# Subtract and exp over two score groups per instruction, with a shorter exp lead, in a raw-Bass GroupNorm and attention kernel

A Trainium2 kernel in raw Bass, reviewed for correctness before it was run.

## The reference

~~~python
import numpy as np
import jax
import jax.numpy as jnp
def _softmax(x, axis=-1):
    return jax.nn.softmax(x, axis=axis)
def _gelu(x):
    return jax.nn.gelu(x, approximate=True)
def _silu(x):
    return jax.nn.silu(x)
def _sigmoid(x):
    return jax.nn.sigmoid(x)
def _layernorm(x, axis=-1, eps=1e-5):
    m = jnp.mean(x, axis=axis, keepdims=True)
    v = jnp.var(x, axis=axis, keepdims=True)
    return (x - m) / jnp.sqrt(v + eps)
def _scatter_add(tgt, idx, src, axis=0):
    return tgt.at[idx].add(src)
def _segment_sum(src, seg, n):
    return jax.ops.segment_sum(src, seg, n)
kernel_name = 'mk_conv_preact_d1_conv_nchw256_61aab5'
def setup_inputs(seed: int = 0):
    np.random.seed(seed)
    _w = jnp.asarray
    def _rec_inputs():
        import jax
        import jax.numpy as jnp
        _gk = jax.random.key(seed)
        x = -0.0002928 + 1 * jax.random.normal(jax.random.fold_in(_gk, 1), (4, 256, 64, 64), jnp.float32)
        return x
    x = _rec_inputs()
    def _L0_conv_setup():
        import jax, jax.numpy as jnp
        import numpy as np
        B, C, H, W = (4, 256, 64, 64)
        CQ = C // 4
        key = jax.random.key(seed)
        k1, k2, k3, k4, k5 = jax.random.split(key, 5)
        x = jax.random.normal(k1, (B, C, H, W), dtype=jnp.float32)
        Wq = jax.random.normal(k2, (CQ, C), dtype=jnp.float32) * (1.0 / np.sqrt(C))
        Wk = jax.random.normal(k3, (CQ, C), dtype=jnp.float32) * (1.0 / np.sqrt(C))
        Wv = jax.random.normal(k4, (C, C), dtype=jnp.float32) * (1.0 / np.sqrt(C))
        gamma = jax.random.normal(k5, (1,), dtype=jnp.float32)
        return {'x': x, 'Wq': Wq, 'Wk': Wk, 'Wv': Wv, 'gamma': gamma}
    _L0_conv_all = _L0_conv_setup()
    _L0_conv_in = {k: v for k, v in _L0_conv_all.items() if k in ('Wq', 'Wk', 'Wv', 'gamma', )}
    del _L0_conv_all
    return {
        "x": x,
        "L0_conv_Wq": _L0_conv_in["Wq"],
        "L0_conv_Wk": _L0_conv_in["Wk"],
        "L0_conv_Wv": _L0_conv_in["Wv"],
        "L0_conv_gamma": _L0_conv_in["gamma"],
    }
def reference(x, L0_conv_Wq, L0_conv_Wk, L0_conv_Wv, L0_conv_gamma):
    import jax
    import jax.numpy as jnp
    def _L0_conv_ref(x, Wq, Wk, Wv, gamma):
        import jax, jax.numpy as jnp
        import numpy as np
        B, C, H, W = (4, 256, 64, 64)
        CQ = C // 4
        size = x.shape
        xf = x.reshape(size[0], size[1], -1)
        f = jnp.einsum('qc,bcn->bqn', Wq, xf)
        g = jnp.einsum('qc,bcn->bqn', Wk, xf)
        h = jnp.einsum('vc,bcn->bvn', Wv, xf)
        scores = jnp.einsum('bqn,bqm->bnm', f, g)
        beta = jax.nn.softmax(scores, axis=1)
        o = jnp.einsum('bvn,bnm->bvm', h, beta)
        out = gamma[0] * o + xf
        return out.reshape(size)
    def _gn(v, G=32, eps=1e-5):
        B_, C_, H_, W_ = v.shape
        g = v.reshape(B_, G, C_ // G, H_, W_)
        m = jnp.mean(g, axis=(2, 3, 4), keepdims=True)
        s = jnp.var(g, axis=(2, 3, 4), keepdims=True)
        return ((g - m) / jnp.sqrt(s + eps)).reshape(v.shape)
    def _ln_c(v, eps=1e-6):
        m = jnp.mean(v, axis=1, keepdims=True)
        s = jnp.var(v, axis=1, keepdims=True)
        return (v - m) / jnp.sqrt(s + eps)
    def _ln_t(v, eps=1e-5):
        m = jnp.mean(v, axis=-1, keepdims=True)
        s = jnp.var(v, axis=-1, keepdims=True)
        return (v - m) / jnp.sqrt(s + eps)
    def _to_tokens(v):
        B_, C_, H_, W_ = v.shape
        return v.reshape(B_, C_, H_ * W_).transpose(0, 2, 1)
    def _from_tokens(t, like):
        B_, C_, H_, W_ = like.shape
        return t.transpose(0, 2, 1).reshape(B_, C_, H_, W_)
    x = x + _L0_conv_ref(_gn(x), L0_conv_Wq, L0_conv_Wk, L0_conv_Wv, L0_conv_gamma)
    return x
_drawn_inputs = setup_inputs
def setup_inputs(seed=0):
    import zlib
    import numpy as np
    out = dict(_drawn_inputs(seed))
    spreads = {}
    factors = {}
    for name, (base, spread) in spreads.items():
        noise = np.random.default_rng([zlib.crc32(name.encode()), seed]).standard_normal(out[name].shape)
        drawn = base * np.exp(spread * noise) if base else spread * noise
        out[name] = jnp.asarray(drawn.astype(out[name].dtype))
    for name, factor in factors.items():
        out[name] = (out[name] * factor).astype(out[name].dtype)
    return out
~~~

## The kernel before

This version passed the check below.

~~~python
import concourse.bass as bass
from concourse import mybir
from contextlib import ExitStack
def groupnorm_attention(nc, x, wqT, wkT, wvT, gamma, out):
    f32, f16, i32 = mybir.dt.float32, mybir.dt.float16, mybir.dt.int32
    ALU, ACT, AX = mybir.AluOpType, mybir.ActivationFunctionType, mybir.AxisListType
    BATCH, C, N = x.shape
    P = 128
    H = C // P
    CQ = wqT.shape[1]
    M = 256
    CPB = N // M
    K = BATCH * CPB
    T = N // P
    GT = 4
    G = T // GT
    GW = GT * M
    MB2 = M // P
    RING = 4
    FGW = 512
    NFG = N // FGW
    NPC = 4
    PC = N // NPC
    VW = 528
    VL0 = 264
    GN = 8
    NG = 32 // GN
    QP = 32
    NQ = P // QP
    NB = M // QP
    CONSTS = 3 + 1 + 2 * NQ - 1
    EPS = 1e-5
    SHIFT = 8.0
    RSQRT_GUESS = 0x5F3759DF
    COEF = 23
    SUB_LEAD = 4
    EXP_LEAD = 3
    FG_FIRST = CPB - 3
    OB = 3
    STAT_FIRST = 1
    COEFS_AT = 5
    NORM_FIRST = 7
    assert 2 * CQ == P and C == H * P and G == NFG == 8 and MB2 == 2 and CPB == 16
    MID, END = 0, 1
    FG_AT = {place: i for i, place in enumerate(
        [(FG_FIRST, g, END) for g in range(7)] + [(FG_FIRST + 1, 0, END)])}
    V_AT = {place: i for i, place in enumerate([(CPB - 1, g, END) for g in range(7)])}
    V_LATE = {place: len(V_AT) + i for i, place in enumerate(
        [(0, 0, END), (0, 1, MID), (0, 1, END), (0, 2, END), (0, 3, MID), (0, 3, END), (0, 4, END),
         (0, 5, MID), (0, 5, END)])}
    NV = 2 * G
    assert len(FG_AT) == NFG and len(V_AT) + len(V_LATE) == NV
    xv = x.rearrange("b (h p) n -> b p h n", p=P)
    ov = out.rearrange("b (h p) n -> b p h n", p=P)
    with ExitStack() as ctx:
        def sb(name, shape, dt):
            return ctx.enter_context(nc.sbuf_tensor(name, shape, dt))
        def sem(name):
            return ctx.enter_context(nc.semaphore(name))
        F1 = sb("F1", [P, N], f16)
        GG = sb("GG", [P, 2, N], f16)
        G1, GL = GG[:, 0, :], GG[:, 1, :]
        V = sb("V", [P, T * VW], f16)
        XH = sb("XH", [P, H, N], f16)
        XL = sb("XL", [P, H, N], f16)
        wqkh = sb("wqkh", [P, H, P + CQ], f16)
        wqkl = sb("wqkl", [P, H, P + CQ], f16)
        wvh = sb("wvh", [P, H, C], f16)
        wvl = sb("wvl", [P, H, C], f16)
        gam = sb("gam", [P, 1], f32)
        ident = sb("ident", [P, P], f32)
        SC = sb("SC", [P, 2 * T * M], f32)
        x0 = SC[:, T * M:2 * T * M].rearrange("p (h n) -> p h n", h=H)
        wqk = SC[:, 0:H * (P + CQ)].rearrange("p (h q) -> p h q", h=H)
        wv = SC[:, H * (P + CQ):H * (P + CQ + C)].rearrange("p (h v) -> p h v", h=H)
        PH = sb("PH", [P, RING, GW], f16)
        PL = sb("PL", [P, RING, GW], f16)
        OSB = sb("OSB", [P, MB2, C], f32)
        OT = sb("OT", [P, H, MB2, NQ, QP], f32)
        ATT = sb("ATT", [P, H, MB2, NQ, QP], f32)
        RES = sb("RES", [P, 2, H, M], f32)
        xin = sb("xin", [P, H, PC], f32)
        xres = sb("xres", [P, H, M], f32)
        XM = sb("XM", [P, GW], f32)
        MT = sb("MT", [P, GW], f32)
        mxs = sb("mxs", [P, NQ, NB], f32)
        mxc = sb("mxc", [P, NB], f32)
        place = sb("place", [P, NQ, NB], f32)
        alike = sb("alike", [P, P], f32)
        rden = sb("rden", [P, MB2], f32)
        stats = sb("stats", [P, H, NPC * 2, 6], f32)
        mv = sb("mv", [P, H, 2], f32)
        cm = sb("cm", [P, 32], f32)
        cv = sb("cv", [P, 32], f32)
        tm = sb("tm", [P, NG, GN], f32)
        tv = sb("tv", [P, NG, GN], f32)
        gvar = sb("gvar", [P, NG], f32)
        gt = sb("gt", [P, NG], f32)
        bm = sb("bm", [P, NG, GN], f32)
        br = sb("br", [P, NG, GN], f32)
        nmean = sb("nmean", [P, 32], f32)
        nrstd = sb("nrstd", [P, 32], f32)
        rscale = sb("rscale", [P, 2, H], f32)
        rbias = sb("rbias", [P, 2, H], f32)
        O = ctx.enter_context(nc.psum_tensor("O", [P, OB, 512], f32))
        S = ctx.enter_context(nc.psum_tensor("S", [P, 2, GW], f32))
        MB = ctx.enter_context(nc.psum_tensor("MB", [P, 512], f32))
        mxq = MB[:, M:M + NB]
        gmean = MB[:, M + 32:M + 32 + NG]
        gr = MB[:, M + 64:M + 64 + NG]
        gd = MB[:, M + 96:M + 96 + 32].rearrange("p (a b) -> p a b", a=NG)
        gd2 = MB[:, M + 128:M + 128 + 32].rearrange("p (a b) -> p a b", a=NG)
        w_in = sem("w_in")
        x0_in = [sem(f"x0_in{i}") for i in range(NPC)]
        xin_in = sem("xin_in")
        xres_in = sem("xres_in")
        out_stored = [sem("out_stored0"), sem("out_stored1")]
        consts = sem("consts")
        places = sem("places")
        w_split = sem("w_split")
        w_hi = sem("w_hi")
        xin_read = sem("xin_read")
        x0_measured = sem("x0_measured")
        coef_step = sem("coef_step")
        coefs_ready = sem("coefs_ready")
        res_coefs = sem("res_coefs")
        xn_ready = sem("xn_ready")
        xh_ready = sem("xh_ready")
        xl_ready = [sem("xl_ready0"), sem("xl_ready1")]
        fg_ready = sem("fg_ready")
        fg_hi = sem("fg_hi")
        fg_done = sem("fg_done")
        g_in = [sem(f"g_in{i}") for i in range(NFG)]
        v_ready = sem("v_ready")
        v_hi = sem("v_hi")
        v_done = sem("v_done")
        s_ready = sem("s_ready")
        s_stored = sem("s_stored")
        s_maxed = sem("s_maxed")
        mx_turned = sem("mx_turned")
        mxq_ready = sem("mxq_ready")
        mxs_ready = sem("mxs_ready")
        mx_shared = sem("mx_shared")
        mxc_ready = sem("mxc_ready")
        mb_ready = sem("mb_ready")
        sub_ready = sem("sub_ready")
        exp_done = sem("exp_done")
        pl_ready = sem("pl_ready")
        weighed = sem("weighed")
        rden_ready = sem("rden_ready")
        osb_ready = sem("osb_ready")
        ot_ready = sem("ot_ready")
        osb_turned = sem("osb_turned")
        att_in = [sem(f"att_in{i}") for i in range(NQ)]
        res_ready = sem("res_ready")
        out_ready = sem("out_ready")
        last_ready = sem("last_ready")
        block = ctx.enter_context(nc.Block())
        def sc(s):
            k, g = divmod(s, G)
            first = (k % 2) * T * M + g * GW
            return SC[:, first:first + GW]
        def piece(p):
            return slice(p * PC, (p + 1) * PC)
        def halves(u):
            top, bottom = slice(0, CQ), slice(CQ, P)
            return (bottom, top) if u % 2 else (top, bottom)
        def bank(k, m):
            return O[:, (MB2 * k + m) % OB, :]
        def spare(k):
            return O[:, (MB2 * k + 2) % OB, :]
        def next_v(k, g, at):
            b, j = divmod(k, CPB)
            if (j, g, at) in V_AT and b + 1 < BATCH:
                return (b + 1) * NV + V_AT[j, g, at]
            if (j, g, at) in V_LATE and b > 0:
                return b * NV + V_LATE[j, g, at]
            return None
        def next_fg(k, g, at):
            b, j = divmod(k, CPB)
            if (j, g, at) in FG_AT and b + 1 < BATCH:
                return (b + 1) * NFG + FG_AT[j, g, at]
            return None
        @block.sync
        def _(sp):
            for q in range(NPC):
                sp.dma_start(x0[:, :, piece(q)], xv[0, :, :, piece(q)]).then_inc(x0_in[q], 16)
            sp.dma_start(wqk[:, :, 0:CQ], wqT.rearrange("(h p) q -> p h q", p=P)).then_inc(w_in, 16)
            sp.dma_start(wqk[:, :, CQ:P], wkT.rearrange("(h p) q -> p h q", p=P)).then_inc(w_in, 16)
            sp.dma_start(wqk[:, :, P:P + CQ], wqT.rearrange("(h p) q -> p h q", p=P)).then_inc(w_in, 16)
            sp.dma_start(wv[:, :, :], wvT.rearrange("(h p) v -> p h v", p=P)).then_inc(w_in, 16)
            sp.dma_start(gam[:, :], gamma).then_inc(w_in, 16)
            def residual_input(k):
                b, j = divmod(k, CPB)
                sp.dma_start(xres[:, :, :], xv[b, :, :, j * M:(j + 1) * M]).then_inc(xres_in, 16)
            def store(k):
                b, j = divmod(k, CPB)
                if k == K - 1:
                    sp.wait_ge(last_ready, 1)
                else:
                    sp.wait_ge(out_ready, k + 1)
                sp.dma_start(ov[b, :, :, j * M:(j + 1) * M], RES[:, k % 2, :, :]).then_inc(out_stored[k % 2], 16)
            def regroup(k):
                sp.wait_ge(osb_turned, k + 1)
                if k > 0:
                    sp.wait_ge(out_ready, k)
                for q in range(NQ):
                    for i in range(NQ):
                        sp.dma_start(ATT[q * QP:(q + 1) * QP, :, :, i, :],
                                     OT[i * QP:(i + 1) * QP, :, :, q, :]).then_inc(att_in[q], 16)
            def load(b, p):
                sp.dma_start(xin[:, :, :], xv[b, :, :, piece(p)]).then_inc(xin_in, 16)
            def double_g(u):
                f, g = halves(u)
                n = slice(u % NFG * FGW, (u % NFG + 1) * FGW)
                sp.wait_ge(fg_done, u + 1)
                sp.dma_start(GG[f, :, n], GG[g, :, n]).then_inc(g_in[u % NFG], 16)
            residual_input(0)
            for u in range(NFG):
                double_g(u)
            for k in range(K):
                b, j = divmod(k, CPB)
                if k > 0:
                    regroup(k - 1)
                    store(k - 1)
                if k + 1 < K:
                    sp.wait_ge(res_ready, k + 1)
                    residual_input(k + 1)
                if b + 1 < BATCH:
                    p = j - STAT_FIRST + 1
                    if 0 <= p < NPC:
                        if p > 0:
                            sp.wait_ge(xin_read, b * NPC + p)
                        elif b > 0:
                            sp.wait_ge(xl_ready[1], NPC * (b + 1))
                            sp.wait_ge(xl_ready[0], NPC * (b + 1))
                        load(b + 1, p)
                    p = j - NORM_FIRST + 1
                    if j == STAT_FIRST + NPC - 1:
                        sp.wait_ge(xin_read, (b + 1) * NPC)
                        load(b + 1, 0)
                    elif 0 < p < NPC:
                        sp.wait_ge(xl_ready[1], NPC * (b + 1) + p)
                        load(b + 1, p)
                    for place, i in FG_AT.items():
                        if place[0] == j:
                            double_g((b + 1) * NFG + i)
            store(K - 1)
            for parity in range(2):
                sp.wait_ge(out_stored[parity], 16 * K // 2)
        @block.gpsimd
        def _(pool):
            pool.memset(V[:, :].rearrange("p (t w) -> p t w", w=VW)[:, :, C:C + 1], 1.0).then_inc(consts, 1)
            pool.memset(ident[:, :], 0.0).then_inc(consts, 1)
            pool.wait_ge(consts, 2)
            pool.affine_select(out=ident[:, :], in_=ident[:, :], compare_op=ALU.not_equal, fill=1.0,
                               base=0, pattern=[[-1, P]], channel_multiplier=1).then_inc(consts, 1)
            pool.memset(alike[:, :], 0.0).then_inc(consts, 1)
            for i, shift in enumerate(range(QP - P, P, QP)):
                pool.wait_ge(consts, 4 + i)
                pool.affine_select(out=alike[:, :], in_=alike[:, :], compare_op=ALU.not_equal, fill=1.0,
                                   base=shift, pattern=[[-1, P]], channel_multiplier=1).then_inc(consts, 1)
            for q in range(NPC):
                pool.wait_ge(xh_ready, 2 * q + 2)
                pool.tensor_tensor(XL[:, 1, piece(q)], x0[:, 1, piece(q)], XH[:, 1, piece(q)],
                                   ALU.subtract).then_inc(xl_ready[1], 1)
            def low_weights(s):
                pool.wait_ge(exp_done, s + 1)
                pool.tensor_tensor(PL[:, s % RING, :], sc(s), PH[:, s % RING, :], ALU.subtract).then_inc(pl_ready, 1)
            def residual(k):
                b = k // CPB
                pool.wait_ge(res_coefs, b + 1)
                pool.wait_ge(xres_in, 16 * (k + 1))
                if k >= 2:
                    pool.wait_ge(out_stored[k % 2], 16 * (k // 2))
                for h in range(H):
                    r = pool.tensor_scalar(RES[:, k % 2, h, :], xres[:, h, :], rscale[:, b % 2, h:h + 1],
                                           rbias[:, b % 2, h:h + 1], ALU.mult, ALU.add)
                r.then_inc(res_ready, 1)
            def add_attention(k):
                for q in range(NQ):
                    pool.wait_ge(att_in[q], 16 * NQ * (k + 1))
                pool.wait_ge(res_ready, k + 1)
                flat = "p h m q n -> p (h m q n)"
                r = RES[:, k % 2, :, :].rearrange("p h n -> p (h n)")
                pool.tensor_tensor(r, r, ATT[:, :, :, :, :].rearrange(flat), ALU.add).then_inc(out_ready, 1)
            def low_input(b, p):
                for h in range(H):
                    pool.wait_ge(xh_ready, 2 * (NPC * b + p) + h + 1)
                    pool.tensor_tensor(XL[:, h, piece(p)], xin[:, h, :], XH[:, h, piece(p)],
                                       ALU.subtract).then_inc(xl_ready[h], 1)
            for s in range(EXP_LEAD):
                low_weights(s)
            for n in range(K * G):
                k, g = divmod(n, G)
                b, j = divmod(k, CPB)
                if n + EXP_LEAD < K * G:
                    low_weights(n + EXP_LEAD)
                if g == 4:
                    residual(k)
                if g == 5 and k > 0:
                    add_attention(k - 1)
                if g == 6 and b + 1 < BATCH and NORM_FIRST <= j < NORM_FIRST + NPC:
                    low_input(b + 1, j - NORM_FIRST)
        @block.tensor
        def _(pe):
            mm = nc.tensor.matmul
            def project_fg(u, o):
                b, i = divmod(u, NFG)
                for h in range(H):
                    pe.wait_ge(xl_ready[h], b * NPC + i // 2 + 1)
                n = slice(i * FGW, (i + 1) * FGW)
                w = slice(i % 2 * CQ, i % 2 * CQ + P)
                for h in range(H):
                    mm(o, wqkh[:, h, w], XH[:, h, n], start=h == 0, stop=False)
                    mm(o, wqkl[:, h, w], XH[:, h, n], start=False, stop=False)
                    m = mm(o, wqkh[:, h, w], XL[:, h, n], start=False, stop=h == H - 1)
                m.then_inc(fg_ready, 1)
            def project_v(u, bank):
                for i in range(2):
                    t = u % NV * 2 + i
                    o = bank[:, i * C:(i + 1) * C]
                    for h in range(H):
                        xh, xl = XH[:, h, t * P:(t + 1) * P], XL[:, h, t * P:(t + 1) * P]
                        mm(o, xh, wvh[:, h, :], start=h == 0, stop=False)
                        mm(o, xh, wvl[:, h, :], start=False, stop=False)
                        m = mm(o, xl, wvh[:, h, :], start=False, stop=h == H - 1)
                m.then_inc(v_ready, 1)
            def scores(q):
                k, g = divmod(q, G)
                cols = slice((k % CPB) * M, (k % CPB + 1) * M)
                def rows(a, i):
                    t = (g + a) * GT + i
                    return slice(t * P, (t + 1) * P)
                def to(a, i):
                    return S[:, a, i * M:(i + 1) * M]
                for a in range(2):
                    if q > 0:
                        pe.wait_ge(s_maxed, q)
                        pe.wait_ge(s_stored, q - 1 + a)
                    for i in (0, 2):
                        mm(to(a, i), F1[:, rows(a, i)], G1[:, cols], start=True, stop=False)
                for i in (0, 2, 1, 3):
                    for a, half in enumerate((slice(0, CQ), slice(CQ, P))):
                        mm(to(a, i), F1[half, rows(a, i)], GL[half, cols], start=i % 2 == 1, stop=i % 2 == 0)
                for a in range(2):
                    for i in (1, 3):
                        m = mm(to(a, i), F1[:, rows(a, i)], G1[:, cols], start=False, stop=True)
                    m.then_inc(s_ready, 1)
            def weigh(n, m):
                k, g = divmod(n, G)
                o = bank(k, m)
                for i in range(GT):
                    t = g * GT + i
                    vh = V[:, t * VW:t * VW + C + 1]
                    vl = V[:, t * VW + VL0:t * VW + VL0 + C]
                    cols = slice(i * M + m * P, i * M + (m + 1) * P)
                    mm(o[:, 0:C + 1], PH[:, n % RING, cols], vh, start=t == 0, stop=False)
                    mm(o[:, 0:C], PH[:, n % RING, cols], vl, start=False, stop=False)
                    w = mm(o[:, 0:C + 1], PL[:, n % RING, cols], vh, start=False, stop=t == T - 1)
                if m == MB2 - 1:
                    w.then_inc(weighed, 1)
            def share_maxima(c, o):
                pe.wait_ge(mxs_ready, c + 1)
                mm(o[:, 0:NQ * NB], alike[:, :], mxs[:, :, :].rearrange("p i j -> p (i j)"),
                   start=True, stop=True).then_inc(mx_shared, 1)
            def turn_output(k):
                pe.wait_ge(osb_ready, MB2 * (k + 1))
                for h in range(H):
                    for m in range(MB2):
                        r = nc.tensor.transpose(spare(k)[:, h * M + m * P:h * M + (m + 1) * P],
                                                OSB[:, m, h * P:(h + 1) * P], ident[:, :])
                r.then_inc(ot_ready, 1)
            pe.wait_ge(consts, CONSTS)
            pe.wait_ge(w_split, 2)
            for i in range(NFG):
                if i >= OB:
                    pe.wait_ge(fg_done, i - OB + 1)
                project_fg(i, O[:, i % OB, :])
                if i % 2 == 1 and i >= 3:
                    pe.wait_ge(fg_done, i - 1)
                    if i == 3:
                        pe.wait_ge(g_in[0], 16)
                    scores((i // 2 - 1) * 2)
            pe.wait_ge(fg_done, NFG)
            scores(G - 2)
            for u in range(NV):
                if u >= 2:
                    pe.wait_ge(v_done, u - 1)
                project_v(u, O[:, u % 2, :])
                if u % 2 == 1 and u < G:
                    scores(G + u - 1)
                if u == 8:
                    share_maxima(0, O[:, 2, :])
            def extra(k, g, at):
                u = next_fg(k, g, at)
                if u is not None:
                    pe.wait_ge(osb_ready, MB2 * k)
                    pe.wait_ge(fg_done, u)
                    project_fg(u, spare(k))
                u = next_v(k, g, at)
                if u is not None:
                    pe.wait_ge(osb_ready, MB2 * k)
                    pe.wait_ge(v_done, u)
                    project_v(u, spare(k))
            for n in range(K * G):
                k, g = divmod(n, G)
                b, j = divmod(k, CPB)
                if g % 2 == 0 and k + 2 < K:
                    nb, i = divmod(k + 2, CPB)
                    if i == 0:
                        pe.wait_ge(fg_done, nb * NFG + g + 2)
                    if g == 0 and i % 2 == 0:
                        pe.wait_ge(g_in[i // 2], 16 * (nb + 1))
                    if g == 4:
                        pe.wait_ge(mxc_ready, k + 2)
                    scores(n + 2 * G)
                pe.wait_ge(pl_ready, n + 1)
                if g == 0:
                    if k == 0:
                        pe.wait_ge(mxc_ready, 1)
                    if j == FG_FIRST + 1 and b + 1 < BATCH:
                        pe.wait_ge(fg_done, (b + 1) * NFG + 7)
                    if j == FG_FIRST + 2 and b + 1 < BATCH:
                        pe.wait_ge(fg_done, (b + 2) * NFG)
                if j == 0:
                    pe.wait_ge(v_done, b * NV + max(2 * g + 2, len(V_AT)) if b else NV)
                if g == 0 and j == 1:
                    pe.wait_ge(v_done, (b + 1) * NV)
                weigh(n, 0)
                extra(k, g, MID)
                if g == 3 and k + 1 < K:
                    read = min(n + 2 * G + 1, K * G)
                    pe.wait_ge(s_stored, read)
                    pe.wait_ge(s_maxed, read)
                    share_maxima(k + 1, S[:, 0, :])
                if g == 0 and k > 0:
                    pe.wait_ge(osb_ready, MB2 * (k - 1) + 1)
                weigh(n, 1)
                extra(k, g, END)
            turn_output(K - 1)
        @block.scalar
        def _(act):
            def store(q):
                act.wait_ge(s_ready, q + 1)
                if q % 2 == 1:
                    act.wait_ge(s_maxed, q)
                if q >= 2 * G:
                    act.wait_ge(pl_ready, q - 2 * G + 1)
                nc.scalar.activation(sc(q), S[:, q % 2, :], ACT.Copy).then_inc(s_stored, 1)
            def exps(s):
                act.wait_ge(sub_ready, s + 1)
                if s >= RING:
                    act.wait_ge(weighed, s - RING + 1)
                nc.scalar.activation(PH[:, s % RING, :], sc(s), ACT.Exp, bias=SHIFT)
                nc.scalar.activation(sc(s), sc(s), ACT.Exp, bias=SHIFT).then_inc(exp_done, 1)
            def round_fg(u, o):
                f, g = halves(u)
                n = slice(u % NFG * FGW, (u % NFG + 1) * FGW)
                act.wait_ge(fg_ready, u + 1)
                nc.scalar.copy(F1[f, n], o[f, :])
                nc.scalar.copy(G1[g, n], o[g, :]).then_inc(fg_hi, 1)
            def round_v(u, o):
                first = u % NV * 2 * VW
                vh = V[:, first:first + 2 * VW].rearrange("p (t w) -> p t w", w=VW)[:, :, 0:C]
                act.wait_ge(v_ready, u + 1)
                nc.scalar.copy(vh, o.rearrange("p (t c) -> p t c", c=C)).then_inc(v_hi, 1)
            def extra(k, g, at):
                u = next_fg(k, g, at)
                if u is not None:
                    round_fg(u, spare(k))
                u = next_v(k, g, at)
                if u is not None:
                    round_v(u, spare(k))
            act.wait_ge(w_in, 80)
            nc.scalar.copy(wqkh[:, :, :], wqk[:, :, :])
            nc.scalar.copy(wvh[:, :, :], wv[:, :, :]).then_inc(w_hi, 1)
            for q in range(NPC):
                for h in range(H):
                    act.wait_ge(xn_ready, H * q + h + 1)
                    nc.scalar.copy(XH[:, h, piece(q)], x0[:, h, piece(q)]).then_inc(xh_ready, 1)
            for i in range(NFG):
                round_fg(i, O[:, i % OB, :])
                if i % 2 == 1 and i >= 3:
                    if i == 3:
                        for h in range(H):
                            act.wait_ge(xl_ready[h], NPC)
                    store(i - 3)
                    store(i - 2)
            store(G - 2)
            store(G - 1)
            for u in range(NV):
                round_v(u, O[:, u % 2, :])
                if u % 2 == 1 and u < G:
                    store(G + u - 1)
                    store(G + u)
            for s in range(EXP_LEAD):
                exps(s)
            for n in range(K * G):
                k, g = divmod(n, G)
                b, j = divmod(k, CPB)
                if n + EXP_LEAD < K * G:
                    exps(n + EXP_LEAD)
                if g % 2 == 0 and k + 2 < K:
                    store(n + 2 * G)
                    store(n + 2 * G + 1)
                extra(k, g, MID)
                extra(k, g, END)
                if g in (4, 6) and b + 1 < BATCH and NORM_FIRST <= j < NORM_FIRST + NPC:
                    p, h = j - NORM_FIRST, g // 2 - 2
                    act.wait_ge(xn_ready, H * ((b + 1) * NPC + p) + h + 1)
                    nc.scalar.copy(XH[:, h, piece(p)], xin[:, h, :]).then_inc(xh_ready, 1)
        @block.vector
        def _(dve):
            ve = nc.vector
            def stepper(n, before):
                done = [n * COEF + before]
                def step(ins):
                    done[0] += 1
                    ins.then_inc(coef_step, 1)
                    dve.wait_ge(coef_step, done[0])
                return step
            def group_means(n):
                step = stepper(n, 0)
                for h in range(H):
                    last = ve.bn_aggr(mv[:, h, :], stats[:, h, :, :].rearrange("p a b -> p (a b)"))
                step(last)
                ve.tensor_copy(cm[:, 0:H], mv[:, :, 0])
                step(ve.tensor_copy(cv[:, 0:H], mv[:, :, 1]))
                flat = "p a b -> p (a b)"
                ve.transpose(tm[:, :, :].rearrange(flat), cm[:, :])
                step(ve.transpose(tv[:, :, :].rearrange(flat), cv[:, :]))
                step(ve.tensor_reduce(gmean, tm[:, :, :], axis=AX.X, op=ALU.add))
                step(ve.tensor_scalar(gmean, gmean, 1.0 / GN, None, ALU.mult))
            def group_variances(n):
                step = stepper(n, 5)
                spread = gmean.unsqueeze(2).to_broadcast([P, NG, GN])
                ve.tensor_copy(bm[:, :, :], spread)
                step(ve.tensor_tensor(gd, tm[:, :, :], spread, ALU.subtract))
                step(ve.tensor_copy(tm[:, :, :], gd))
                step(ve.tensor_tensor(gd2, tm[:, :, :], gd, ALU.mult))
                step(ve.tensor_tensor(tv[:, :, :], tv[:, :, :], gd2, ALU.add))
                step(ve.tensor_reduce(gvar[:, :], tv[:, :, :], axis=AX.X, op=ALU.add))
                step(ve.tensor_scalar(gvar[:, :], gvar[:, :], 1.0 / GN, EPS, ALU.mult, ALU.add))
            def newton(step):
                step(ve.tensor_tensor(gt[:, :], gvar[:, :], gr, ALU.mult))
                step(ve.scalar_tensor_tensor(gt[:, :], gt[:, :], -0.5, gr, ALU.mult, ALU.mult))
                step(ve.scalar_tensor_tensor(gr, gt[:, :], 1.5, gr, ALU.add, ALU.mult))
            def guess_roots(n):
                step = stepper(n, 11)
                step(ve.tensor_scalar(gt[:, :].bitcast(i32), gvar[:, :].bitcast(i32), 1, None,
                                      ALU.logical_shift_right))
                step(ve.tensor_scalar(gr.bitcast(i32), gt[:, :].bitcast(i32), -1.0, float(RSQRT_GUESS),
                                      ALU.mult, ALU.add))
                newton(step)
            def finish_roots(n):
                step = stepper(n, 16)
                newton(step)
                newton(step)
            def spread_coefficients(n):
                step = stepper(n, 22)
                flat = "p a b -> p (a b)"
                ve.transpose(nmean[:, :], bm[:, :, :].rearrange(flat))
                step(ve.tensor_copy(br[:, :, :], gr.unsqueeze(2).to_broadcast([P, NG, GN])))
                ve.transpose(nrstd[:, :], br[:, :, :].rearrange(flat)).then_inc(coefs_ready, 1)
                dve.wait_ge(coefs_ready, n + 1)
                ve.tensor_scalar(rscale[:, n % 2, :], nrstd[:, 0:H], 1.0, None, ALU.add)
                ve.scalar_tensor_tensor(rbias[:, n % 2, :], nmean[:, 0:H], -1.0, nrstd[:, 0:H],
                                        ALU.mult, ALU.mult).then_inc(res_coefs, 1)
            def normalise(buf, h):
                return ve.tensor_scalar(buf, buf, nmean[:, h:h + 1], nrstd[:, h:h + 1], ALU.subtract, ALU.mult)
            def maximum(q):
                c, g = divmod(q, G)
                scores = S[:, q % 2, :]
                dve.wait_ge(s_ready, q + 1)
                if g == 0:
                    return
                if g == 1:
                    dve.wait_ge(s_stored, q)
                    if c > 0:
                        dve.wait_ge(mx_turned, c)
                    ve.tensor_tensor(XM[:, :], scores, sc(q - 1), ALU.max).then_inc(s_maxed, 2)
                    return
                if q % 2 == 0:
                    dve.wait_ge(s_stored, q + 1)
                dve.wait_ge(s_maxed, q + 1 if q % 2 == 0 else q - 1)
                ve.tensor_tensor(XM[:, :], scores, XM[:, :], ALU.max).then_inc(s_maxed, 1)
            def turn_maxima(c):
                dve.wait_ge(s_maxed, G * (c + 1))
                if c > 0:
                    dve.wait_ge(mxq_ready, c)
                ve.transpose(MT[:, :], XM[:, :]).then_inc(mx_turned, 1)
            def quadrant_maxima(c):
                dve.wait_ge(mx_turned, c + 1)
                ve.tensor_reduce(mxq, MT[:, :].rearrange("p (i j n) -> p j i n", i=GT, j=NB), axis=AX.XY,
                                 op=ALU.max).then_inc(mxq_ready, 1)
                dve.wait_ge(mxq_ready, c + 1)
                if c == 0:
                    dve.wait_ge(places, 2)
                else:
                    dve.wait_ge(mx_shared, c)
                ve.tensor_tensor(mxs[:, :, :], place[:, :, :], mxq.unsqueeze(1).to_broadcast([P, NQ, NB]),
                                 ALU.mult).then_inc(mxs_ready, 1)
            def column_maxima(c, o):
                dve.wait_ge(mx_shared, c + 1)
                if c > 0:
                    dve.wait_ge(mb_ready, c)
                ve.tensor_reduce(mxc[:, :], o[:, 0:NQ * NB].rearrange("p (i j) -> p j i", i=NQ), axis=AX.X,
                                 op=ALU.max).then_inc(mxc_ready, 1)
            def spread_maxima(c):
                dve.wait_ge(mxc_ready, c + 1)
                if c > 0:
                    dve.wait_ge(sub_ready, c * G)
                ve.transpose(MB[:, 0:M], mxc[:, :].unsqueeze(2).to_broadcast([P, NB, QP])).then_inc(mb_ready, 1)
            def subtract(s):
                k = s // G
                dve.wait_ge(mb_ready, k + 1)
                dve.wait_ge(s_stored, s + 1)
                tile = sc(s).rearrange("p (i m) -> p i m", i=GT)
                ve.tensor_tensor(tile, tile, MB[:, 0:M].unsqueeze(1).to_broadcast([P, GT, M]),
                                 ALU.subtract).then_inc(sub_ready, 1)
            def low_fg(u, o):
                f, g = halves(u)
                n = slice(u % NFG * FGW, (u % NFG + 1) * FGW)
                dve.wait_ge(fg_hi, u + 1)
                ve.tensor_tensor(F1[g, n], o[f, :], F1[f, n], ALU.subtract)
                ve.tensor_tensor(GL[g, n], o[g, :], G1[g, n], ALU.subtract).then_inc(fg_done, 1)
            def low_v(u, o):
                first = u % NV * 2 * VW
                group = V[:, first:first + 2 * VW].rearrange("p (t w) -> p t w", w=VW)
                dve.wait_ge(v_hi, u + 1)
                ve.tensor_tensor(group[:, :, VL0:VL0 + C], o.rearrange("p (t c) -> p t c", c=C),
                                 group[:, :, 0:C], ALU.subtract).then_inc(v_done, 1)
            def extra(k, g, at):
                u = next_fg(k, g, at)
                if u is not None:
                    low_fg(u, spare(k))
                u = next_v(k, g, at)
                if u is not None:
                    low_v(u, spare(k))
            def divide(k):
                dve.wait_ge(weighed, (k + 1) * G)
                for m in range(MB2):
                    r = ve.reciprocal(rden[:, m:m + 1], bank(k, m)[:, C:C + 1])
                r.then_inc(rden_ready, 1)
            def scale_output(k):
                dve.wait_ge(rden_ready, k + 1)
                if k > 0:
                    dve.wait_ge(osb_turned, k)
                for m in range(MB2):
                    ve.tensor_scalar(OSB[:, m, :], bank(k, m)[:, 0:C], rden[:, m:m + 1], gam[:, :],
                                     ALU.mult, ALU.mult).then_inc(osb_ready, 1)
            def turn_blocks(k):
                dve.wait_ge(osb_ready, MB2 * (k + 1))
                if k > 0:
                    for q in range(NQ):
                        dve.wait_ge(att_in[q], 16 * NQ * k)
                ve.transpose(OT[:, :, :, :, :].rearrange("p h m q n -> p h m (q n)"),
                             OSB[:, :, :].rearrange("p m (h c) -> p h m c", h=H)).then_inc(osb_turned, 1)
            def add_residual(k):
                dve.wait_ge(res_ready, k + 1)
                dve.wait_ge(ot_ready, 1)
                ve.tensor_tensor(RES[:, k % 2, :, :], spare(k).rearrange("p (h m) -> p h m", h=H),
                                 RES[:, k % 2, :, :], ALU.add).then_inc(last_ready, 1)
            ve.memset(place[:, :, :], 0.0).then_inc(places, 1)
            dve.wait_ge(places, 1)
            for i in range(NQ):
                last = ve.memset(place[i * QP:(i + 1) * QP, i, :], 1.0)
            last.then_inc(places, 1)
            ve.memset(cm[:, :], 0.0)
            ve.memset(cv[:, :], 1.0)
            for q in range(NPC):
                dve.wait_ge(x0_in[q], 16)
                for a in range(2 * q, 2 * q + 2):
                    for h in range(H):
                        last = ve.bn_stats(stats[:, h, a, :], x0[:, h, a * 512:(a + 1) * 512])
            last.then_inc(x0_measured, 1)
            dve.wait_ge(x0_measured, 1)
            group_means(0)
            group_variances(0)
            guess_roots(0)
            finish_roots(0)
            spread_coefficients(0)
            for q in range(NPC + 1):
                if q < NPC:
                    for h in range(H):
                        normalise(x0[:, h, piece(q)], h).then_inc(xn_ready, 1)
                if q > 0:
                    dve.wait_ge(xh_ready, 2 * q)
                    ve.tensor_tensor(XL[:, 0, piece(q - 1)], x0[:, 0, piece(q - 1)], XH[:, 0, piece(q - 1)],
                                     ALU.subtract).then_inc(xl_ready[0], 1)
                if q == 0:
                    dve.wait_ge(w_hi, 1)
                    ve.tensor_tensor(wqkl[:, :, :], wqk[:, :, :], wqkh[:, :, :], ALU.subtract).then_inc(w_split, 1)
                    ve.tensor_tensor(wvl[:, :, :], wv[:, :, :], wvh[:, :, :], ALU.subtract).then_inc(w_split, 1)
            for i in range(NFG):
                low_fg(i, O[:, i % OB, :])
                if i % 2 == 1 and i >= 3:
                    maximum(i - 2)
                    maximum(i - 3)
            maximum(G - 1)
            maximum(G - 2)
            turn_maxima(0)
            for u in range(NV):
                low_v(u, O[:, u % 2, :])
                if u % 2 == 1 and u < G:
                    maximum(G + u)
                    maximum(G + u - 1)
                if u == 5:
                    quadrant_maxima(0)
                if u == G - 1:
                    turn_maxima(1)
                if u == 10:
                    column_maxima(0, O[:, 2, :])
                    spread_maxima(0)
            for s in range(SUB_LEAD):
                subtract(s)
            for n in range(K * G):
                k, g = divmod(n, G)
                b, j = divmod(k, CPB)
                if g == 0 and k > 0:
                    divide(k - 1)
                    scale_output(k - 1)
                if g % 2 == 0 and k + 2 < K:
                    maximum(n + 2 * G + 1)
                if n + SUB_LEAD < K * G:
                    subtract(n + SUB_LEAD)
                if g % 2 == 0 and k + 2 < K:
                    maximum(n + 2 * G)
                if g == 7 and k + 2 < K:
                    turn_maxima(k + 2)
                if g == 1 and k > 0:
                    turn_blocks(k - 1)
                if g == 1 and k + 1 < K:
                    quadrant_maxima(k + 1)
                if g == 3 and k + 1 < K:
                    column_maxima(k + 1, S[:, 0, :])
                    spread_maxima(k + 1)
                extra(k, g, MID)
                extra(k, g, END)
                if g in (3, 5) and b + 1 < BATCH:
                    part = g // 2 - 1
                    if STAT_FIRST <= j < STAT_FIRST + NPC:
                        p = j - STAT_FIRST
                        dve.wait_ge(xin_in, 16 * (2 * NPC * b + p + 1))
                        for h in range(H):
                            last = ve.bn_stats(stats[:, h, 2 * p + part, :], xin[:, h, part * 512:(part + 1) * 512])
                        if part == 1:
                            last.then_inc(xin_read, 1)
                    if NORM_FIRST <= j < NORM_FIRST + NPC:
                        p = j - NORM_FIRST
                        dve.wait_ge(xin_in, 16 * (2 * NPC * b + NPC + p + 1))
                        normalise(xin[:, part, :], part).then_inc(xn_ready, 1)
                if b + 1 < BATCH:
                    if (j, g) == (COEFS_AT, 3):
                        dve.wait_ge(xin_read, (b + 1) * NPC)
                        group_means(b + 1)
                    if (j, g) == (COEFS_AT, 5):
                        group_variances(b + 1)
                    if (j, g) == (COEFS_AT, 7):
                        guess_roots(b + 1)
                    if (j, g) == (COEFS_AT + 1, 3):
                        finish_roots(b + 1)
                    if (j, g) == (COEFS_AT + 1, 5):
                        spread_coefficients(b + 1)
            divide(K - 1)
            scale_output(K - 1)
            add_residual(K - 1)
def kernel(**inputs):
    import numpy as np
    import concourse.bacc as bacc
    from concourse.bass_utils import run_bass_kernel_spmd
    f32 = mybir.dt.float32
    x = np.ascontiguousarray(inputs["x"])
    b, c, hh, ww = x.shape
    arrays = {
        "x": x.reshape(b, c, hh * ww),
        "wqT": np.ascontiguousarray(np.transpose(inputs["L0_conv_Wq"])),
        "wkT": np.ascontiguousarray(np.transpose(inputs["L0_conv_Wk"])),
        "wvT": np.ascontiguousarray(np.transpose(inputs["L0_conv_Wv"])),
        "gamma": np.ascontiguousarray(np.broadcast_to(np.asarray(inputs["L0_conv_gamma"]).reshape(1, 1), (128, 1))),
    }
    nc = bacc.Bacc("TRN2", target_bir_lowering=False, num_devices=1)
    args = [nc.dram_tensor(n, a.shape, f32, kind="ExternalInput").ap() for n, a in arrays.items()]
    out = nc.dram_tensor("out", (b, c, hh * ww), f32, kind="ExternalOutput").ap()
    groupnorm_attention(nc, *args, out)
    r = run_bass_kernel_spmd(nc, [arrays], core_ids=[0])
    return r.results[0]["out"].reshape(b, c, hh, ww)
~~~

## The change

The softmax's subtraction of the column maximum on VectorE and its two Exp passes on ScalarE now cover two adjacent 1024-column score groups per instruction, so each engine issues half as many instructions and pays the fixed cost half as often. A new view `sc2` spans the pair. The semaphores `sub_ready` and `exp_done` advance by two, and the exp lead drops from 3 to 2 so that pairs fit the four-slot PH/PL ring. GpSimd and TensorE still consume one group at a time.

~~~diff
--- before.py
+++ after.py
@@ -33,9 +33,9 @@
     SHIFT = 8.0
     RSQRT_GUESS = 0x5F3759DF
     COEF = 23
     SUB_LEAD = 4
-    EXP_LEAD = 3
+    EXP_LEAD = 2
     FG_FIRST = CPB - 3
     OB = 3
     STAT_FIRST = 1
     COEFS_AT = 5
@@ -159,8 +159,12 @@
         def sc(s):
             k, g = divmod(s, G)
             first = (k % 2) * T * M + g * GW
             return SC[:, first:first + GW]
+        def sc2(s):
+            k, g = divmod(s, G)
+            first = (k % 2) * T * M + g * GW
+            return SC[:, first:first + 2 * GW]
         def piece(p):
             return slice(p * PC, (p + 1) * PC)
         def halves(u):
             top, bottom = slice(0, CQ), slice(CQ, P)
@@ -448,13 +452,14 @@
                 if q >= 2 * G:
                     act.wait_ge(pl_ready, q - 2 * G + 1)
                 nc.scalar.activation(sc(q), S[:, q % 2, :], ACT.Copy).then_inc(s_stored, 1)
             def exps(s):
-                act.wait_ge(sub_ready, s + 1)
+                act.wait_ge(sub_ready, s + 2)
                 if s >= RING:
-                    act.wait_ge(weighed, s - RING + 1)
-                nc.scalar.activation(PH[:, s % RING, :], sc(s), ACT.Exp, bias=SHIFT)
-                nc.scalar.activation(sc(s), sc(s), ACT.Exp, bias=SHIFT).then_inc(exp_done, 1)
+                    act.wait_ge(weighed, s - RING + 2)
+                nc.scalar.activation(PH[:, s % RING:s % RING + 2, :].rearrange("p r w -> p (r w)"), sc2(s),
+                                     ACT.Exp, bias=SHIFT)
+                nc.scalar.activation(sc2(s), sc2(s), ACT.Exp, bias=SHIFT).then_inc(exp_done, 2)
             def round_fg(u, o):
                 f, g = halves(u)
                 n = slice(u % NFG * FGW, (u % NFG + 1) * FGW)
                 act.wait_ge(fg_ready, u + 1)
@@ -493,14 +498,13 @@
                 round_v(u, O[:, u % 2, :])
                 if u % 2 == 1 and u < G:
                     store(G + u - 1)
                     store(G + u)
-            for s in range(EXP_LEAD):
-                exps(s)
+            exps(0)
             for n in range(K * G):
                 k, g = divmod(n, G)
                 b, j = divmod(k, CPB)
-                if n + EXP_LEAD < K * G:
+                if n % 2 == 0 and n + EXP_LEAD < K * G:
                     exps(n + EXP_LEAD)
                 if g % 2 == 0 and k + 2 < K:
                     store(n + 2 * G)
                     store(n + 2 * G + 1)
@@ -614,12 +618,12 @@
                 ve.transpose(MB[:, 0:M], mxc[:, :].unsqueeze(2).to_broadcast([P, NB, QP])).then_inc(mb_ready, 1)
             def subtract(s):
                 k = s // G
                 dve.wait_ge(mb_ready, k + 1)
-                dve.wait_ge(s_stored, s + 1)
-                tile = sc(s).rearrange("p (i m) -> p i m", i=GT)
-                ve.tensor_tensor(tile, tile, MB[:, 0:M].unsqueeze(1).to_broadcast([P, GT, M]),
-                                 ALU.subtract).then_inc(sub_ready, 1)
+                dve.wait_ge(s_stored, s + 2)
+                tile = sc2(s).rearrange("p (i m) -> p i m", i=2 * GT)
+                ve.tensor_tensor(tile, tile, MB[:, 0:M].unsqueeze(1).to_broadcast([P, 2 * GT, M]),
+                                 ALU.subtract).then_inc(sub_ready, 2)
             def low_fg(u, o):
                 f, g = halves(u)
                 n = slice(u % NFG * FGW, (u % NFG + 1) * FGW)
                 dve.wait_ge(fg_hi, u + 1)
@@ -712,9 +716,9 @@
                     turn_maxima(1)
                 if u == 10:
                     column_maxima(0, O[:, 2, :])
                     spread_maxima(0)
-            for s in range(SUB_LEAD):
+            for s in range(0, SUB_LEAD, 2):
                 subtract(s)
             for n in range(K * G):
                 k, g = divmod(n, G)
                 b, j = divmod(k, CPB)
@@ -722,9 +726,9 @@
                     divide(k - 1)
                     scale_output(k - 1)
                 if g % 2 == 0 and k + 2 < K:
                     maximum(n + 2 * G + 1)
-                if n + SUB_LEAD < K * G:
+                if n % 2 == 0 and n + SUB_LEAD < K * G:
                     subtract(n + SUB_LEAD)
                 if g % 2 == 0 and k + 2 < K:
                     maximum(n + 2 * G)
                 if g == 7 and k + 2 < K:
~~~

## The check

The check is the build for the chip, then a run in the instruction-level simulator with its race detector on. The run must end, and the outputs must be finite and agree with the reference within bounds. The ways it can end:

A. it passes
B. a data race: two accesses to the same memory (SBUF, PSUM or DRAM) that nothing orders, a PSUM bank conflict among them
C. a semaphore race: a wait that different increments can meet, or an increment or clear that is not ordered with a wait and can change what the wait sees
D. deadlock or hang: instructions wait on each other for ever, whether the build finds the cycle, the simulator stops, or the run times out
E. NaN or inf turns up in an output or on the way
F. wrong values: finite, but they differ from the reference by more than the check allows
G. a read of memory that was never written or still holds another tile's data, or an access out of bounds
H. the build refuses the kernel: no space, an operand or instruction that the hardware rules do not allow, or a check of the builder such as low-precision accumulation
I. the chip stops the program with an error

## The review, before the run

Sizes: `GW` = 1024, `G` = 8, `RING` = 4, `K*G` = 512. Pairs start at even `s`.

**Coverage.** VectorE issues `subtract(0)` and `subtract(2)`, then `subtract(n+4)` at even n up to 506, so the last pair is (510, 511). ScalarE issues `exps(0)`, then `exps(n+2)` at even n up to 508, ending with the same pair. GpSimd runs `low_weights` 0 and 1, then n+2 up to 511. `sub_ready`, `exp_done` and `pl_ready` all end at 512.

**Shapes.** With g even, `sc2` never leaves its chunk. `s % RING` is 0 or 2, so the PH slice is 0:2 or 2:4 and merges into 2048 contiguous columns. The subtract tile is [P, 8, 256] against MB broadcast to the same shape, with only one PSUM input.

**PH/PL ring.** `exps(s)` overwrites the slots of s-4 and s-3. It waits `weighed` >= s-2, so `weigh(s-3)` is complete. That weigh needed `pl_ready`, so GpSimd's reads of those PH slots are finished too. `low_weights` has no wait of its own on PL. It inherits the ordering through `exp_done`, which holds for both members of the pair.

**`exp_done` in steps of two.** `low_weights(s)` waits s+1. For even s only the step from s to s+2 satisfies it; for odd s the same step reaches it exactly. Waits that fall inside a step already occur with `s_maxed`, which is raised by 2.

**SC.** `subtract(s)` waits `s_stored` >= s+2, so both stores have landed. `exps(s)` waits `sub_ready` >= s+2. `store(q)` waits `pl_ready` >= q-15, so GpSimd has read the old group. At trip n the live groups are distinct: store into the slots of n and n+1, exp on n+2 and n+3, subtract on n+4 and n+5. The in-place second Exp follows the first in ScalarE order, as before.

**MB.** The last subtract of chunk k is the pair (k,6),(k,7) at trip (k,2). `spread_maxima(k+1)` at (k,3) waits `sub_ready` >= 8(k+1), which that pair reaches. The first subtract of chunk k+1 is at (k,4), after the new maxima.

**Deadlock, the place that deserves the least trust.** At g = 0, VectorE's `maximum(n+17)` waits for `store(n+16)` before it reaches `subtract(n+4)`. ScalarE reaches that store only after `exps(n+2)`, which needs `sub_ready` >= n+4. VectorE has subtracted through n+3 by then, so the count is exactly n+4, including n = 0 from the two initial calls. `exps(n+2)` also needs `weighed` >= n, the same bound the old code had at even trips.

`store(n+17)` needs `pl_ready` >= n+2, which is `low_weights(n+1)` at GpSimd trip n-1. That is one trip later than before, so GpSimd's work at trip n-2 now comes first.
- For n = (k,6) that work is `residual(k)`, whose input the sync queue issued in iteration k-1.
- For n = (k+1,0) it is `low_input`, which needs the XH copies ScalarE makes at (k,4) and (k,6).
- `add_attention` at (k,5) follows `low_weights(k,7)` and needs `turn_blocks` at VectorE (k,1).

All of these look backwards, so no cycle appears.

**Indirect ordering of the output banks.** `weigh((k,0),0)` reuses the bank that `scale_output(k-2)` reads for m = 1. When there is no extra projection, the protection runs through `pl_ready`, `exp_done` and `sub_ready` back to VectorE. The subtract for (k,0) still runs at (k-1,4), after `scale_output(k-2)` at (k-1,0), so the chain survives.

**Odd ScalarE trips** lose their exp waits. The V and F1 writes there are ordered by `v_ready` and `fg_ready`, and the spare bank by `v_done`, `fg_done` and `osb_ready`. None of them relied on the exp waits.

**Numerics.** The arithmetic per element, the bias and the dtypes are unchanged.

Chances: A 93%, B 2%, C 1%, D 2%, E 0.3%, F 0.7%, G 0.3%, H 0.5%, I 0.2%.
Forecast: A.

## The result

The version passed the check. It also gave the right result on a Trainium2 chip.

## An earlier try

An earlier version of this change failed with a data race:

~~~text
RaceCondition: Single-core race (core 0)
WRITE(SC) without proper synchronization with prior op READ(SC) which is Activation instruction #59, but this WRITE is only synchronized with Activation instructions through #58.
Prior Instruction I-23079 : ACT Activation wait:S[sub_ready]>=2 out=[dt.float16@PH_set:[[4096, 128], [1, 2048]]] in=[dt.float32@SC_set:[[16384, 128], [1, 2048]], 8, 1, 0] func=ActivationFunctionType.Exp 
Current Instruction I-23080 : ACT Activation out=[dt.float32@SC_set:[[16384, 128], [1, 1024]]] in=[dt.float32@SC_set:[[16384, 128], [1, 1024]], 8, 1, 0] func=ActivationFunctionType.Exp  update:S[exp_done]++1
~~~

From that version to this one:

~~~diff
--- before.py
+++ after.py
@@ -458,8 +458,7 @@
                     act.wait_ge(weighed, s - RING + 2)
                 nc.scalar.activation(PH[:, s % RING:s % RING + 2, :].rearrange("p r w -> p (r w)"), sc2(s),
                                      ACT.Exp, bias=SHIFT)
-                for i in range(2):
-                    nc.scalar.activation(sc(s + i), sc(s + i), ACT.Exp, bias=SHIFT).then_inc(exp_done, 1)
+                nc.scalar.activation(sc2(s), sc2(s), ACT.Exp, bias=SHIFT).then_inc(exp_done, 2)
             def round_fg(u, o):
                 f, g = halves(u)
                 n = slice(u % NFG * FGW, (u % NFG + 1) * FGW)
~~~

## Which parts matter

Each of these was run through the same check:

- the change without its part at lines 37 to 37 (from `EXP_LEAD = 3`) of the kernel before: was refused by the build ("IndexError: slice (Some(3), Some(5), None) for dimension 1 is out of range [0, 4] for [128, 4, 1024] /   line 790, in kernel: groupnorm_attention(nc, *args, out) /   line 446, in groupnorm_attention: @block.scalar")
- the change without its part at lines 452 to 498 (from `act.wait_ge(sub_ready, s + 1)`) of the kernel before: read memory that it had not written, or went out of bounds ("RuntimeError: Attempt to read data for sbuf tensor PH (id: 18) accessed memory that's uninitialized")
- the change without its part at lines 618 to 621 (from `dve.wait_ge(s_stored, s + 1)`) of the kernel before: produced NaN or inf ("NonfiniteError: PH has 45714 nonfinite elements, 34.87701416015625%")

## Why

**The two Exp passes over SC.** The first Exp reads `sc2(s)` into PH. The second rewrites the same bytes with `nc.scalar.activation(sc2(s), sc2(s), ACT.Exp, bias=SHIFT).then_inc(exp_done, 2)`. No wait stands between them.

The earlier try differed only here. It split the second pass into two 1024-wide instructions on `sc(s + i)`, and the detector reported a write to SC against the preceding Activation's read. The message fits s = 0: `wait:S[sub_ready]>=2` equals s + 2 only there. The read covers `[1, 2048]` and the write `[1, 1024]`.

The kernel before, where both passes were 1024 wide, passed; this version, where both are 2048 wide, passes. The evidence therefore says that program order on ScalarE alone is not enough for the detector, and that here an in-place Exp, which itself reads and rewrites exactly the range the previous instruction read, is accepted. The detector's exact rule is not shown. Nor do the runs show whether the split form would go wrong on a chip.

**The PH/PL ring.** `EXP_LEAD = 2` keeps every pair start even, so `s % RING` is 0 or 2. With the lead left at 3, trip n = 0 calls `exps(3)`, which slices PH at 3:5. The build refused exactly that slice. Reuse is ordered by `act.wait_ge(weighed, s - RING + 2)`, which covers both old slots, s-4 and s-3. A bound one lower was not run.

**Producer and caller must change together.** The run without lines 452 to 498 restores the one-group `exps` and its prologue but keeps the even-trip guard. Groups 0, 1, 2, 4, 6 and so on are then computed, and group 3 never is. `exp_done` still reaches 4 once group 4 is done, so `low_weights(3)` passes its wait and reads PH slot 3, which nothing has written. That matches the uninitialised read of PH.

The run without lines 618 to 621 restores the one-group `subtract` while its callers step by two. `subtract(0)` and `subtract(2)` raise `sub_ready` to 2. `exps(0)` then exponentiates groups 0 and 1, although group 1 still holds raw scores.

The printed share fits this. With a bias of 8, fp16 overflows for scores above about 3.1. The reference's scores have a spread of about 8, so roughly 35% should overflow, and the tool prints 34.877%. 45714 elements at that share means 131072 in all, one 128 × 1024 group.

**Store before subtract.** `dve.wait_ge(s_stored, s + 2)` makes both ScalarE stores land before VectorE rewrites the pair. `act.wait_ge(pl_ready, q - 2 * G + 1)` keeps the next store out of a group that GpSimd still reads. Weakening either on its own was not run.

**MB.** The last pair of chunk k is subtracted at trip (k,2), before `spread_maxima(k+1)` at (k,3), which waits `sub_ready` for all of chunk k. Chunk k+1's first pair comes at (k,4).

**Progress.** At an even trip n with k + 2 < K, ScalarE runs `exps(n+2)` and then `store(n+16)` and `store(n+17)`. The `pl_ready` wait of the last needs `low_weights(n+1)`, which GpSimd issues at its trip n-1 (before its loop for n = 0) and whose own wait is met by `exps(n)`, issued at ScalarE trip n-2 (or as the initial `exps(0)`). GpSimd's earlier work stands ahead of it in order, and the review traced that work. These dependences point backwards, and the run ended.

The runs do not test the remaining parts one by one, such as the even-trip guards, and none measures time.

## On a chip

This version also gave the right result on a Trainium2 chip, as the result states; the number of runs and the speed are not shown. The two Exp instructions still have no semaphore between the read and the rewrite of SC: the Trainium skill's page "VectorE: DVE Perf Modes" measures stale reads between unsynchronised VectorE instructions, but nothing shown measures this read-then-write case on ScalarE.

## The review in hindsight

The forecast of A was right. What decided it was the counting: both waits in `exps` raised by one, to s + 2 and s - RING + 2, the even pair starts against the four-slot ring, and the tracing of `store(n+17)` back to `low_weights(n+1)` and the GpSimd work ahead of it.

There is one real flaw. The review cleared the in-place pass with "The in-place second Exp follows the first in ScalarE order, as before." Engine order holds equally for the earlier try, which the detector refused, so that argument would have cleared a failing version too.

What the review did not compare is the two instructions' ranges. The code shows it directly: the first reads `sc2(s)` and the second writes `sc2(s)`, the same 2048 columns, just as the kernel before used `sc(s)` for both.

## What to carry to other kernels

When instructions are widened to cover several groups, check every neighbour on the same engine that touches those bytes. Here a rewrite of half of what the previous instruction read was reported as a race, while a rewrite of exactly the same range passed; that is what these runs showed, not a rule that such a rewrite needs no wait. Change the operand width, the loop step, the wait bound and the increment together: a count can reach its bound while one group was never produced, which gave an uninitialised read in one run and overflow in another. Check also that the starting lead, the loop step and the ring size are all multiples of the new width, because a slice that starts off that grid can cross the end of the ring.
